# A change to a kernel

A Trainium2 kernel in Tile for eight cores. Each change is traced through the code before it is run; then its result is given, and at the end why.

## The inputs

From the reference program:

~~~python
kernel_name = 'mk_decoder_preln_d1_seqx_r4_a5c9f9'
~~~

The reference program's inputs, by name, type and shape, before any split over the cores:

~~~text
x: bfloat16 [16, 256, 256]
ctx_1024: bfloat16 [16, 256, 256]
L0_attn_w_qkv: bfloat16 [256, 768]
L0_attn_w_out: bfloat16 [256, 256]
L0_attn_b_out: bfloat16 [256]
L0_xattn_ln_media_w: bfloat16 [256]
L0_xattn_ln_media_b: bfloat16 [256]
L0_xattn_ln_lat_w: bfloat16 [256]
L0_xattn_ln_lat_b: bfloat16 [256]
L0_xattn_Wq: bfloat16 [256, 512]
L0_xattn_Wk: bfloat16 [256, 512]
L0_xattn_Wv: bfloat16 [256, 512]
L0_xattn_Wout: bfloat16 [512, 256]
L0_ffn_Wm: bfloat16 [256, 256]
L0_ffn_bm: bfloat16 [256]
L0_ffn_expert_emb: bfloat16 [32, 16]
L0_ffn_W1: bfloat16 [16, 32, 128]
L0_ffn_b1: bfloat16 [16, 128]
L0_ffn_W2: bfloat16 [16, 128, 32]
L0_ffn_b2: bfloat16 [16, 32]
L0_ffn_Wo: bfloat16 [256, 256]
L0_ffn_bo: bfloat16 [256]
~~~

## The kernel

This version passes the check below. Parts that the changes do not touch are left out, as marked.

~~~python
import contextlib
import itertools
import numpy as np
from concourse import bass, mybir
from concourse.kernels.custom_comms.operand import DstId, remote_transfer
from concourse.libnrt import (
    TRN2_NUM_CORES_PER_NODE as NODE,
    PhysicalAddress,
    get_dma_mask_from_physical,
    logical_to_physical_core_id,
)
BF = mybir.dt.bfloat16
F32 = mybir.dt.float32
ALU = mybir.AluOpType
ACTF = mybir.ActivationFunctionType
AX = mybir.AxisListType
EPS = 1e-5
RMAX = 1.0e18
RMIN = 1.0e-18
BIG = 1.0e9
def input_shard_spec():
    sh = (("core_a", "core_b", "hbm"), None, None)
    return {"x": sh, "ctx_1024": sh}
def _const_arrays():
    eye = np.ascontiguousarray((np.eye(128, dtype=np.float32).view(np.uint32) >> 16).astype(np.uint16))
    theta = (1.0 / 10000.0 ** (np.arange(0, 16, 2, dtype=np.float32) / np.float32(16))).astype(np.float32)
    ang = np.outer(np.concatenate([np.arange(j, 256, 2) for j in range(2)]).astype(np.float32), theta)
    d = np.arange(128) % 16
    cf = np.zeros((128, 88), np.float32)
    cf[:, 0:64] = eye.view(np.float32)
    cf[:, 64:80] = -1e-6 * np.arange(16)
    for h in range(8):
        cf[:, 80 + h] = np.arange(128) // 16 == h
    rt = np.zeros((128, 2, 256), np.float32)
    rt[:, 0] = np.cos(ang).T[d % 8]
    rt[:, 1] = np.sin(ang).T[d % 8] * np.where(d < 8, -1.0, 1.0)[:, None]
    ct = np.zeros((128, 256), np.float32)
    for hp in range(4):
        for e in range(16):
            a = e // 6
            ct[32 * hp + e, 32 * a:32 * a + 32] = 1.0
            ct[32 * hp + e, 96 + e] = 1.0
    sel = np.zeros((128, 4, 128), np.float32)
    for hp in range(4):
        sel[32 * hp:32 * hp + 32, hp] = ct[32 * hp:32 * hp + 32, 0:128]
    sel = np.ascontiguousarray((sel.reshape(128, 512).view(np.uint32) >> 16).astype(np.uint16))
    sa = np.zeros((128, 268), np.float32)
    sa[:, 0:256] = sel.view(np.float32)
    for e in range(16):
        for b in range(6):
            sa[96 + e, 256 + b] = 1.0 if e % 6 == b else 0.0
            sa[96 + e, 262 + b] = 0.0 if e % 6 == b else -BIG
    return cf, rt, sa
def kernel(tc, ins, outs):
    nc = tc.nc
# ... lines 56 to 59 left out
    with contextlib.ExitStack() as es:
        pool = lambda n, b, **k: es.enter_context(tc.tile_pool(name=n, bufs=b, **k))
        cp = pool("const", 1)
        wp = pool("work", 2)
# ... lines 64 to 66 left out
        def ps(g, shape, dt=F32):
            t = mmp.tile([128, 512], F32, name=f"mm{g}", tag=f"mm{g}")
            ap = t[:]
            if dt == BF:
                ap = ap.bitcast(BF)
            n = int(np.prod(shape[1:]))
            ap = ap[:, 0:n]
            if len(shape) == 3:
                ap = ap.rearrange("p (a b) -> p a b", a=shape[1])
            elif len(shape) == 4:
                ap = ap.rearrange("p (a b c) -> p a b c", a=shape[1], b=shape[2])
            return ap
        HM = 12
        def ring(pat, **k):
            return wp.tile([128, 1024], BF, name="hm", tag="hm", bufs=HM)[:].rearrange(pat, **k)
        def bg():
            return big.tile([128, 2, 512], F32, name="bgt", tag="bgt")
        def mm(out, l, r, start=True, stop=True):
            nc.tensor.matmul(out, l, r, start=start, stop=stop)
        def wload(name, src, shape, q=None):
            t = cp.tile(shape, BF, name=name)
            (q or nc.sync).dma_start(out=t[:], in_=src)
            return t
        cf = cp.tile([128, 88], F32, name="cf")
        rt = cp.tile([128, 2, 256], F32, name="rt")
        x_sb = [wload("x0", ins["x"][0].rearrange("(p j) d -> p j d", j=2), [128, 2, 256])]
        nc.scalar.dma_start(out=cf[:], in_=cf_d[:])
        wqkv = cp.tile([128, 2, 768], BF, name="wqkv")
# ... lines 95 to 99 left out
        ident = cf[:, 0:64].bitcast(BF)
        nhalf = cp.tile([128, 2], F32, name="nhalf")
        nc.gpsimd.memset(nhalf[:], -0.5)
        warm = cp.tile([128, 2], F32, name="warm")
        nc.scalar.activation(warm[:], nhalf[:], ACTF.Exp)
        zero = cp.tile([128, 512], BF, name="zero")
        nc.vector.memset(zero[:].bitcast(F32), 0.0)
        vec = cp.tile([128, 128], BF, name="vec")
        nc.gpsimd.memset(vec[:].bitcast(F32), 0.0)
        wout = wload("wout", ins["L0_attn_w_out"].rearrange("(c p) n -> p c n", p=128), [128, 2, 256], nc.scalar)
        bout = wload("bout", ins["L0_attn_b_out"][:].unsqueeze(0), [1, 256], nc.scalar)
        for i, n in enumerate(["L0_xattn_ln_media_w", "L0_xattn_ln_media_b", "L0_xattn_ln_lat_w", "L0_xattn_ln_lat_b", "L0_ffn_bm"]):
            nc.sync.dma_start(out=vec[2 * i:2 * i + 2, :], in_=ins[n].rearrange("(c p) -> c p", p=128))
        nc.sync.dma_start(out=vec[10:26, :], in_=ins["L0_ffn_b1"][:, :])
        wk = wload("wk", ins["L0_xattn_Wk"].rearrange("(c p) n -> p c n", p=128), [128, 2, 512])
        wv = wload("wv", ins["L0_xattn_Wv"].rearrange("(c p) n -> p c n", p=128), [128, 2, 512])
        wq = wload("wq", ins["L0_xattn_Wq"].rearrange("(c p) n -> p c n", p=128), [128, 2, 512])
        wo2 = wload("wo2", ins["L0_xattn_Wout"].rearrange("(c p) n -> p c n", p=128), [128, 4, 256])
        wm = wload("wm", ins["L0_ffn_Wm"].rearrange("(c p) n -> p c n", p=128), [128, 2, 256])
        sa = cp.tile([128, 268], F32, name="sa")
        selA = sa[:, 0:256].bitcast(BF).rearrange("p (h m) -> p h m", h=4)
        w1 = cp.tile([128, 2, 16, 128], BF, name="w1")
        w1m = cp.tile([128, 6, 128], BF, name="w1m")
        w2 = cp.tile([128, 6, 3, 32], BF, name="w2")
        b1r = cp.tile([128, 128], BF, name="b1r")
        embD = cp.tile([128, 64], BF, name="embD")
        b2bd = cp.tile([128, 128], BF, name="b2bd")
        def load_ffn():
            for t in (embD[:], b2bd[:], w1m[:].rearrange("p b i -> p (b i)")):
                nc.gpsimd.memset(t.bitcast(F32), 0.0)
            nc.gpsimd.memset(w2[:, 4:6, 2, :], 0.0)
            for a in range(4):
                nc.sync.dma_start(out=embD[32 * a:32 * a + 32, 16 * a:16 * a + 16], in_=ins["L0_ffn_expert_emb"][:, :])
            for a in range(2):
                nc.sync.dma_start(out=w1[32 * a:32 * a + 32, a], in_=ins["L0_ffn_W1"].rearrange("e d i -> d e i"))
            for a in range(3):
                n = min(6, 16 - 6 * a)
                nc.sync.dma_start(out=w2[:, 0:n, a, :], in_=ins["L0_ffn_W2"][6 * a:6 * a + n].rearrange("b i o -> i b o"))
            nc.sync.dma_start(out=sa[:], in_=sa_d[:])
            nc.sync.dma_start(out=b1r[96:112], in_=ins["L0_ffn_b1"][:, :])
            for a in range(3):
                n = min(6, 16 - 6 * a)
                nc.sync.dma_start(out=w1m[32 * a:32 * a + 32, 0:n], in_=ins["L0_ffn_W1"][6 * a:6 * a + n].rearrange("b d i -> d b i"))
            for a in range(4):
                nc.sync.dma_start(out=b2bd[32 * a + 16:32 * a + 32, 32 * a:32 * a + 32], in_=ins["L0_ffn_b2"][:, :])
        wo = cp.tile([128, 2, 256], BF, name="wo")
        bo = cp.tile([1, 256], BF, name="bo")
        va_ = [cp.tile([128, 2, 16, 17], BF, name=f"va{b}") for b in range(2)]
        xv_ = [cp.tile([128, 4, 8, 65], BF, name=f"xv{b}") for b in range(2)]
        RC = cp.tile([128, 2, 2, 24], F32, name="RC")
        ones = cp.tile([128, 1], BF, name="ones")
        ones_r = cp.tile([1, 128], BF, name="ones_r")
        vecT = cp.tile([128, 26], F32, name="vecT")
        b2T = cp.tile([128, 128], BF, name="b2T")
        b2wo = cp.tile([128, 2, 256], BF, name="b2wo")
        wr = ring("p (c n) -> p c n", c=2)
        for i in range(2):
            nc.scalar.copy(wr.rearrange("p c (h y d) -> p c h y d", y=2, d=8)[:, :, :, i, :], wqkv[:, :, 0:512].rearrange("p c (h y d) -> p c h y d", y=2, d=8)[:, :, :, 1 - i, :])
        def setup_x():
            pv = ps(0, [128, 128], BF)
            nc.tensor.transpose(pv, vec[:], ident)
            nc.vector.tensor_copy(vecT[:], pv[:, 0:26])
        def setup_ffn():
            nc.sync.dma_start(out=wo[:], in_=ins["L0_ffn_Wo"].rearrange("(c p) n -> p c n", p=128))
            nc.sync.dma_start(out=bo[:], in_=ins["L0_ffn_bo"][:].unsqueeze(0))
            for b in range(6):
                nc.gpsimd.tensor_scalar(w1m[96:112, b, :], b1r[96:112], sa[96:112, 256 + b:257 + b], sa[96:112, 262 + b:263 + b], op0=ALU.mult, op1=ALU.add)
            pb = ps(1, [128, 128], BF)
            nc.tensor.transpose(pb, b2bd[:], ident)
            nc.vector.tensor_copy(b2T[:], pb)
            pw = ps(1, [128, 2, 256])
            for c in range(2):
                mm(pw[:, c], b2T[:], wo[:, c, :])
            nc.vector.tensor_copy(b2wo[:], pw)
        def set_ones():
            for v in va_:
                nc.gpsimd.memset(v[:, :, :, 16:17], 1.0)
            for v in xv_:
                nc.gpsimd.memset(v[:, :, :, 64:65], 1.0)
            nc.gpsimd.memset(ones[:], 1.0)
            nc.gpsimd.memset(ones_r[:], 1.0)
        hmask = [ring("p (h t) -> p h t", h=4) for _ in range(2)]
        def set_hmask():
            for h in range(8):
                nc.gpsimd.tensor_copy(hmask[h // 4][:, h % 4], cf[:, 80 + h:81 + h].to_broadcast([128, 256]))
        def warm_up(n):
            t = ps(1, [128, 512])
            for _ in range(n):
                mm(t, zero[:, 0:128], zero[:])
        def stats(src, j, mv):
            st = wp.tile([128, 6], F32, name="st", tag="st", bufs=16)
            nc.vector.bn_stats(st[:], src)
            nc.vector.bn_aggr(mv[:, j, :], st[:])
        def ln_factor(mv, tag, double=False):
            ve = wp.tile([128, 2], F32, name="ve", tag="ve" + tag)
            nc.vector.tensor_scalar(ve[:], mv[:, :, 1], 1.0 + EPS if double else 1.0, EPS * EPS if double else EPS, op0=ALU.mult, op1=ALU.add)
            rs = wp.tile([128, 2], F32, name="rs", tag="rs" + tag)
            nc.gpsimd.tensor_tensor(rs[:], ve[:], nhalf[:, 0:2], op=ALU.pow)
            return mv, rs
        def ln_stats(src, tag, factor=True):
            mv = wp.tile([128, 2, 2], F32, name="mv", tag="mv" + tag)
            for j in range(2):
                stats(src[:, j, :], j, mv)
            return ln_factor(mv, tag) if factor else mv
        def ln_apply(b, src, st):
            mv, rs = st
            xn = wp.tile([128, 2, 256], BF, name="xn", tag="xn", bufs=6)
            for j in range(2):
                nc.vector.tensor_scalar(xn[:, j, :], src[:, j, :], mv[:, j, 0:1], rs[:, j:j + 1], op0=ALU.subtract, op1=ALU.mult)
            pt = ps(b, [128, 2, 256], BF)
            for c in range(2):
                for j in range(2):
                    nc.tensor.transpose(pt[:, c, 128 * j:128 * j + 128], xn[:, j, 128 * c:128 * c + 128], ident)
            return pt
        def run(*gens):
            for g in gens:
                for _ in g:
                    pass
        S = [dict() for _ in range(2)]
        def attn_norm(b):
            pt = ln_apply(b, x_sb[b][:], S[b]["st"])
            xnT = wp.tile([128, 2, 256], BF, name="xnT", tag="xnT")
            nc.scalar.copy(xnT[:], pt)
            S[b].update(xnT=xnT, qk=cp.tile([128, 2, 2, 256], BF, name=f"qk{b}"), qT=cp.tile([128, 2, 8, 256], BF, name=f"qT{b}"))
        def attn_qk(b, c2):
            xnT = S[b]["xnT"]
            if (b, c2) == (0, 0):
# ... lines 227 to 240 left out
        def attn_rope(b, c2):
            qk, qT = S[b]["qk"], S[b]["qT"]
            t1 = wp.tile([128, 2, 256], BF, name="t1", tag="t1")
            t2 = wp.tile([128, 2, 256], BF, name="t2", tag="t2")
# ... lines 245 to 251 left out
        def attn_v(b):
            xnT = S[b]["xnT"]
            pvv = ps(b, [128, 2, 256])
            for j in range(2):
                for c in range(2):
                    mm(pvv[:, j], xnT[:, c, 128 * j:128 * j + 128], wqkv[:, c, 512:768], c == 0, c == 1)
            (nc.scalar.copy if b else nc.vector.tensor_copy)(va_[b][:, :, :, 0:16], pvv.rearrange("p j (h d) -> p j h d", d=16))
        def new_P():
            return wp.tile([128, 8192], BF, name="P", tag="P")
        def attn_scores(b):
            P = S[b]["P"] = new_P()
# ... lines 263 to 273 left out
        def safe_block(b, s_ps, n, scale, dsts):
            nm = wp.tile([128, 1], F32, name="snm", tag="snm")
            nc.vector.tensor_reduce(nm[:], s_ps, axis=AX.X, op=ALU.max, negate=True)
            nc.vector.tensor_scalar(nm[:], nm[:], scale, None, op0=ALU.mult)
            e = wp.tile([128, 512], BF, name="sex", tag="sex", bufs=1)
            nc.scalar.activation(e[:, 0:n], s_ps, ACTF.Exp, bias=nm[:], scale=scale)
            pt = ps(b, [128, n], BF)
            for k in range(n // 128):
                nc.tensor.transpose(pt[:, 128 * k:128 * k + 128], e[:, 128 * k:128 * k + 128], ident)
            nc.vector.tensor_copy(dsts, pt.rearrange("p (k q) -> p k q", q=128))
        def attn_scores_safe(b):
            P = S[b]["P"] = new_P()
            qT, kT = S[b]["qT"], S[b]["qk"]
            Pv = P[:].rearrange("p (k h q) -> p k h q", k=2, h=16)
            for j in range(2):
                for h in range(16):
                    c = h // 8
                    sp = ps(b, [128, 256])
                    mm(sp, qT[:, c, h % 8, 128 * j:128 * j + 128], kT[:, c, 1, :])
                    safe_block(b, sp, 256, 0.25, Pv[:, :, h, 128 * j:128 * j + 128])
        def attn_out(b):
# ... lines 295 to 297 left out
            x1 = s["x1"] = rp.tile([128, 2, 256], F32, name="x1", tag="x1")
            os_, oTs = [], []
            for j in range(2):
# ... lines 301 to 309 left out
                o = wp.tile([128, 16, 16], BF, name="o", tag=f"o{b}")
# ... lines 311 to 313 left out
            for j in range(2):
# ... lines 315 to 317 left out
                oT = wp.tile([128, 2, 128], BF, name="oT", tag=f"oT{b}")
# ... lines 319 to 321 left out
            mv = s["zmv"] = wp.tile([128, 2, 2], F32, name="mv", tag="mvz")
# ... lines 323 to 330 left out
        def x_ctx(b, g):
# ... lines 332 to 347 left out
            nc.scalar.copy(xv[:, 0:2, :, 0:64], t[:].rearrange("p k (h d) -> p k h d", d=64))
        def x_k(b, half, m2, g=None, act=False):
            kv, xk = S[b]["kv"], S[b]["xk"]
            pk = ps(b if g is None else g, [128, 2, 256])
            for mi in range(2):
                m = 2 * m2 + mi
                for c in range(2):
                    mm(pk[:, mi, :], wk[:, c, 128 * m:128 * m + 128], kv[:, c, 256 * half:256 * half + 256], c == 0, c == 1)
            (nc.scalar.copy if act else nc.vector.tensor_copy)(xk[:, 2 * m2:2 * m2 + 2, 256 * half:256 * half + 256], pk)
        def x_v(b, half, g=None, act=False):
            kv, xv = S[b]["kv"], S[b]["xv"]
            for k2 in range(2):
                kt = 2 * half + k2
                pvv = ps(b if g is None else g, [128, 512])
                for c in range(2):
                    mm(pvv, kv[:, c, 128 * kt:128 * kt + 128], wv[:, c, :], c == 0, c == 1)
                (nc.scalar.copy if act else nc.vector.tensor_copy)(xv[:, kt, :, 0:64], pvv.rearrange("p (h d) -> p h d", d=64))
                yield
        def x_norm(b):
            s = S[b]
            st = ln_factor(s["zmv"], "z", True)
            yield
            pt = ln_apply(b, s["x1"][:], st)
            yield
            for c in range(2):
                nc.vector.tensor_scalar(s["kv"][:, c, 256:512], pt[:, c, :], vecT[:, 4 + c:5 + c], vecT[:, 6 + c:7 + c], op0=ALU.mult, op1=ALU.add)
            s["xq"] = ring("p (m t) -> p m t", m=4)
            yield
        def x_q(b, m2):
            kv, xq = S[b]["kv"], S[b]["xq"]
            pk = ps(b, [128, 2, 256])
            for mi in range(2):
                m = 2 * m2 + mi
                for c in range(2):
                    mm(pk[:, mi, :], wq[:, c, 128 * m:128 * m + 128], kv[:, c, 256:512], c == 0, c == 1)
            (nc.vector.tensor_copy if m2 or b else nc.scalar.copy)(xq[:, 2 * m2:2 * m2 + 2, :], pk)
        def x_scores(b, k2, m2):
            s = S[b]
            xk, xq = s["xk"], s["xq"]
            Pv = s["P"][:].rearrange("p (h k q) -> p h k q", h=8, k=4)
            for c in (2 * m2, 2 * m2 + 1):
                t = bg()
                for ki in range(2):
                    kt = 2 * k2 + ki
                    for r in range(2):
                        mm(t[:, r, 256 * ki:256 * ki + 256], xk[64 * r:64 * r + 64, c, 128 * kt:128 * kt + 128], xq[64 * r:64 * r + 64, c, :])
                nc.scalar.activation(Pv[:, 2 * c:2 * c + 2, 2 * k2:2 * k2 + 2, :].rearrange("p r k q -> p r (k q)"), t[:], ACTF.Exp, scale=0.125)
                yield
        def x_scores_safe(b):
            s = S[b]
            xk, xq = s["xk"], s["xq"]
            Pv = s["P"][:].rearrange("p (h k q) -> p h k q", h=8, k=4)
            for j in range(2):
                for h in range(8):
                    rows = slice(64 * (h % 2), 64 * (h % 2) + 64)
                    sp = ps(b, [128, 512])
                    mm(sp, xq[rows, h // 2, 128 * j:128 * j + 128], xk[rows, h // 2, :])
                    safe_block(b, sp, 512, 0.125, Pv[:, h, :, 128 * j:128 * j + 128])
        def x_out(b):
            s = S[b]
            xv, x1 = s["xv"], s["x1"]
            Pv = s["P"][:].rearrange("p (h k q) -> p h k q", h=8, k=4)
            x2 = s["x2"]
            o2 = [wp.tile([128, 8, 64], BF, name="xo", tag=f"xo{b}") for _ in range(2)]
            for hh in range(2):
                for j in range(2):
                    po = ps(b, [128, 4, 65])
                    for h4 in range(4):
                        h = 4 * hh + h4
                        for kt in range(4):
                            mm(po[:, h4, :], Pv[:, h, kt, 128 * j:128 * j + 128], xv[:, kt, h, :], kt == 0, kt == 3)
                        if h4 == 1:
                            yield
                    rc = RC[:, b, j, 16 + 4 * hh:20 + 4 * hh]
                    nc.vector.reciprocal(rc, po[:, :, 64])
                    nc.vector.tensor_tensor(o2[j][:, 4 * hh:4 * hh + 4, :], po[:, :, 0:64], rc.unsqueeze(2).to_broadcast([128, 4, 64]), op=ALU.mult)
                    yield
            oTs = []
            for j in range(2):
                pt2 = ps(b, [128, 4, 128], BF)
                for c in range(4):
                    nc.tensor.transpose(pt2[:, c, :], o2[j][:].rearrange("p h d -> p (h d)")[:, 128 * c:128 * c + 128], ident)
                oT = wp.tile([128, 4, 128], BF, name="xoT", tag=f"xoT{b}")
                nc.vector.tensor_copy(oT[:], pt2)
                oTs.append(oT)
                yield
            mv = s["fmv"] = wp.tile([128, 2, 2], F32, name="mv", tag="mvf")
            for j in range(2):
                py = ps(b, [128, 256])
                for c in range(4):
                    mm(py, oTs[j][:, c, :], wo2[:, c, :], c == 0, c == 3)
                nc.vector.tensor_tensor(x2[:, j, :], py, x1[:, j, :], op=ALU.add)
                stats(x2[:, j, :], j, mv)
                yield
        def bad_flag():
            rcf = RC[:].rearrange("p b j h -> p (b j h)")
            fx = wp.tile([128, 2], F32, name="fmx", tag="fmx")
            nc.vector.tensor_reduce(fx[:, 0:1], rcf, axis=AX.X, op=ALU.max)
            nc.vector.tensor_reduce(fx[:, 1:2], rcf, axis=AX.X, op=ALU.min)
            g1 = wp.tile([128, 1], F32, name="fg1", tag="fg1")
            nc.vector.tensor_scalar(g1[:], fx[:, 0:1], RMAX, None, op0=ALU.is_le)
            nc.vector.scalar_tensor_tensor(good[:], fx[:, 1:2].to_broadcast([128, 32]), RMIN, g1[:].to_broadcast([128, 32]), op0=ALU.is_ge, op1=ALU.mult)
            with tc.collective(replica_groups=[list(range(8))], shared_outs=[goods[:]], sems=1) as cc:
                inc = cc.remote_dma_broadcast_einops(goods[:], good[:], remote_sem=cc.sems[0], repeat="R p f -> S p R f")
                cc.wait_inc(cc.sems[0], inc, acquire=[goods[:]])
        def bad_sum():
            pf = ps(0, [128, 256])
            mm(pf[0:1, :], ones[:], goods[:].rearrange("p r f -> p (r f)"))
            ft = wp.tile([1, 1], F32, name="fft", tag="fft")
            nc.vector.tensor_reduce(ft[:], pf[0:1, :], axis=AX.X, op=ALU.add)
            nc.vector.tensor_scalar(fl[:], ft[:], 128.0 * 256 - 0.5, None, op0=ALU.is_lt)
        def rexp(x, tmp):
            nc.scalar.activation(x, x, ACTF.Tanh, scale=0.5)
            nc.vector.tensor_scalar(tmp, x, -1.0, 1.0, op0=ALU.mult, op1=ALU.add)
            nc.vector.reciprocal(tmp, tmp)
            nc.vector.scalar_tensor_tensor(x, x, 1.0, tmp, op0=ALU.add, op1=ALU.mult)
        def ffn_pre(b):
            s = S[b]
            st = ln_factor(s["fmv"], "f")
            yield
            pt = ln_apply(b, s["x2"][:], st)
            fT = wp.tile([128, 2, 256], BF, name="fT", tag="fT")
            nc.vector.tensor_copy(fT[:], pt)
            yield
            ph = ps(b, [128, 2, 256])
            for c2 in range(2):
                for c in range(2):
                    mm(ph[:, c2], wm[:, c, 128 * c2:128 * c2 + 128], fT[:, c, :], c == 0, c == 1)
            for c2 in range(2):
                nc.vector.tensor_scalar(s["hT"][:, c2, :], ph[:, c2], vecT[:, 8 + c2:9 + c2], None, op0=ALU.add)
            yield
        def new_R(bs):
            R = new_P()
            for i, b in enumerate(bs):
                S[b]["t4"] = R[:, 4096 * i:4096 * i + 2048].rearrange("p (h t) -> p h t", h=8)
                S[b]["ohT"] = R[:, 4096 * i + 2048:4096 * i + 3072].rearrange("p (c k t) -> p c k t", c=2, k=2)
                nc.gpsimd.memset(R[96:128, 4096 * i:4096 * i + 2048].bitcast(F32), float(np.array([0x3F803F80], np.uint32).view(np.float32)[0]))
        def ffn_route(b):
            s = S[b]
            hT, t4 = s["hT"], s["t4"]
            pl = ps(b, [128, 16, 16])
            for j in range(2):
                for c in range(2):
                    mm(pl[:, 8 * j + 4 * c:8 * j + 4 * c + 4, :].rearrange("p h e -> p (h e)"), hT[:, c, 128 * j:128 * j + 128], embD[:])
            t4v = t4.rearrange("p (c hp) t -> p hp c t", c=2)
            for hp in range(2 if b == 0 else 0, 4):
                for a in range(3):
                    nc.sync.dma_start(out=t4v[32 * a:32 * a + 32, hp], in_=hT[32 * hp:32 * hp + 32])
            B3 = [128, 16, 16]
            f32 = lambda n, shape: wp.tile(shape, F32, name=n, tag=n, bufs=1)
            L, Lm, E, Et = (f32(n, B3) for n in ("L", "Lm", "E", "Et"))
            mx, w, d, sm = f32("mx", [128, 2, 16]), f32("w", [128, 2, 16]), f32("d12", [128, 16]), f32("sm", [128, 16])
            U = wp.tile([128, 2, 16, 32], BF, name="U", tag="U", bufs=1)
            wide = lambda a: a.unsqueeze(2).to_broadcast(B3)
            nc.vector.tensor_tensor(L[:], pl, cf[:, 64:80].unsqueeze(1).to_broadcast(B3), op=ALU.add)
            nc.vector.tensor_reduce(mx[:, 0], L[:], axis=AX.X, op=ALU.max)
            nc.gpsimd.tensor_tensor(E[:], L[:], wide(mx[:, 0]), op=ALU.subtract)
            nc.vector.tensor_tensor(U[:, 0, :, 0:16], L[:], wide(mx[:, 0]), op=ALU.is_equal)
            nc.vector.scalar_tensor_tensor(Lm[:], U[:, 0, :, 0:16], -3.0e38, L[:], op0=ALU.mult, op1=ALU.add)
            nc.vector.tensor_reduce(mx[:, 1], Lm[:], axis=AX.X, op=ALU.max)
            nc.vector.tensor_tensor(d[:], mx[:, 1], mx[:, 0], op=ALU.subtract)
            rexp(E[:], Et[:])
            rexp(d[:], w[:, 1])
            nc.vector.tensor_tensor(U[:, 1, :, 0:16], Lm[:], wide(mx[:, 1]), op=ALU.is_equal)
            nc.vector.tensor_reduce(sm[:], E[:], axis=AX.X, op=ALU.add)
            nc.vector.reciprocal(w[:, 0], sm[:])
            nc.vector.tensor_tensor(w[:, 1], w[:, 0], d[:], op=ALU.mult)
            for k in range(2):
                nc.vector.tensor_tensor(U[:, k, :, 16:32], U[:, k, :, 0:16], wide(w[:, k]), op=ALU.mult)
            Uw = U[:, :, :, 16:32].rearrange("p k h e -> p (k h) e")
            if b == 0:
                nc.vector.tensor_tensor(s["wd"][:], U[:, 0, :, 16:32], U[:, 1, :, 16:32], op=ALU.add)
            nc.vector.tensor_reduce(s["wa"][:, :, 0:2], Uw[:, :, 0:12].rearrange("p h (a b) -> p h a b", b=6), axis=AX.X, op=ALU.add)
            nc.vector.tensor_reduce(s["wa"][:, :, 2], Uw[:, :, 12:16], axis=AX.X, op=ALU.add)
            s["U"] = U
        def ffn_turn(b):
            U, ohT = S[b]["U"], S[b]["ohT"]
            for hh in range(2):
                pu = ps(1, [128, 2, 256], BF)
                for k in range(2):
                    for j in range(2):
                        nc.tensor.transpose(pu[:, k, 128 * j:128 * j + 128], U[:, k, 8 * j + 4 * hh:8 * j + 4 * hh + 4, :].rearrange("p h e -> p (h e)"), ident)
                nc.vector.tensor_copy(ohT[:, hh], pu)
        def ffn_dense(b):
            s = S[b]
            hT, wd, cmb = s["hT"], s["wd"], s["cmb"]
            acc = wp.tile([128, 2, 4, 32], BF, name="acc", tag="acc", bufs=1)
            for g in range(4):
                y = [ps(b, [128, 4, 4, 32]) for _ in range(2)]
                for ei in range(4):
                    e = 4 * g + ei
                    t = bg()
                    for r in range(2):
                        mm(t[:, r, :], w1[:, r, e, :], hT[:].rearrange("p c t -> p (c t)"))
                    hm = ring("p (r c t) -> p r c t", r=2, c=2)
                    nc.scalar.activation(hm.rearrange("p r c t -> p r (c t)"), t[:], ACTF.Gelu, bias=vecT[:, 10 + e:11 + e])
                    for r in range(2):
                        for j in range(2):
                            for c in range(2):
                                mm(y[r][:, 2 * j + c, ei, :], hm[:, r, c, 128 * j:128 * j + 128], w2[:, e % 6, e // 6, :])
                    yield
                Ym = wp.tile([128, 2, 4, 4, 32], BF, name="Ym", tag="Ym")
                for r in range(2):
                    wv_ = wd[:].rearrange("p (jc hp) e -> p jc hp e", hp=4)[:, :, r, 4 * g:4 * g + 4]
                    nc.vector.tensor_tensor(Ym[:, r], y[r], wv_.unsqueeze(3).to_broadcast([128, 4, 4, 32]), op=ALU.mult)
                y1 = wp.tile([128, 2, 4, 2, 32], BF, name="y1", tag="y1")
                Yv, yv = Ym[:].rearrange("p r g e o -> p (r g) e o"), y1[:].rearrange("p r g e o -> p (r g) e o")
                nc.vector.tensor_tensor(yv, Yv[:, :, 0:2], Yv[:, :, 2:4], op=ALU.add)
                av = acc[:].rearrange("p r g o -> p (r g) o")
                if g == 0:
                    nc.vector.tensor_tensor(av, yv[:, :, 0], yv[:, :, 1], op=ALU.add)
                    continue
                y2 = wp.tile([128, 2, 4, 32], BF, name="y2", tag="y2", bufs=1)
                nc.vector.tensor_tensor(y2[:].rearrange("p r g o -> p (r g) o"), yv[:, :, 0], yv[:, :, 1], op=ALU.add)
                if g < 3:
                    nc.vector.tensor_tensor(acc[:], acc[:], y2[:], op=ALU.add)
                else:
                    nc.vector.tensor_tensor(cmb[:, :, 0:2, :].rearrange("p g r o -> p r g o"), acc[:], y2[:], op=ALU.add)
        def ffn_mask(b, p):
            X = wp.tile([128, 2, 2, 256], BF, name="X", tag="X")
            for hi in range(2):
                h = 2 * p + hi
                t = ps(0 if (b, p > 0) == (1, True) else 1, [128, 2, 256])
                mm(t.rearrange("p k t -> p (k t)"), selA[:, h % 4], S[b]["ohT"][:, h // 4].rearrange("p k t -> p (k t)"))
                nc.vector.tensor_tensor(X[:, hi], t, S[b]["t4"][:, h].unsqueeze(1).to_broadcast([128, 2, 256]), op=ALU.mult)
            return X
        def ffn_mid(b, p, X, bb):
            hm = ring("p (r n) -> p r n", r=2)
            t = bg()
            for hi in range(2):
                mm(t[:, hi, :], w1m[:, bb, :], X[:, hi].rearrange("p k t -> p (k t)"))
            nc.scalar.activation(hm, t[:], ACTF.Gelu)
            return hm
        def ffn_out(b, p, hm):
            wa, cmb = S[b]["wa"], S[b]["cmb"]
            Ym = wp.tile([128, 2, 2, 2, 96], BF, name="Ym", tag="Ym")
            n = 0
# ... lines 585 to 598 left out
            y1 = wp.tile([128, 2, 2, 96], BF, name="y1", tag="y1")
            nc.vector.tensor_tensor(y1[:], Ym[:, :, 0], Ym[:, :, 1], op=ALU.add)
            y2 = wp.tile([128, 2, 2, 32], BF, name="y2m", tag="y2m")
# ... lines 602 to 604 left out
            yield
        def ffn_weigh(b, p, hi, py, Ym):
            nc.vector.tensor_tensor(Ym[:, hi].rearrange("p k j (a o) -> p (k j) a o", o=32), py.rearrange("p k j (a o) -> p (k j) a o", o=32), S[b]["wa"][:].rearrange("p (kj h) a -> p h kj a", h=8)[:, 2 * p + hi].unsqueeze(3).to_broadcast([128, 4, 3, 32]), op=ALU.mult)
        def ffn_masked(seq, X, done, mid=None):
            out, late, end = iter(()), None, iter(())
            for i, (b, p) in enumerate(seq):
# ... lines 611 to 626 left out
            if late[0]:
                go(end)
            run(out, end)
        def ffn_tail(b):
            s = S[b]
            cmb, ohT, x2, ot = s["cmb"], s["ohT"], s["x2"], s["ot"]
            def start(pf, j):
                mm(pf, ones_r[:], bo[:], True, False)
                for k in range(2):
                    for c in range(2):
                        mm(pf, ohT[:, c, k, 128 * j:128 * j + 128], b2wo[:, c, :], False, False)
            if b:
                t = bg()
                pfs = [t[:, j, 0:256] for j in range(2)]
# ... lines 641 to 644 left out
            for j in range(2):
                pc = ps(b, [128, 2, 128], BF)
                for c in range(2):
                    nc.tensor.transpose(pc[:, c, :], cmb[:, 2 * j + c].rearrange("p h o -> p (h o)"), ident)
                cT = wp.tile([128, 2, 128], BF, name="cT", tag="cT", bufs=4)
# ... lines 650 to 662 left out
        again = nc.dram_tensor("again", [2, 7, 128, 512], BF, kind="Internal")
        good = cp.tile([128, 32], BF, name="good")
        fl = cp.tile([1, 1], mybir.dt.int32, name="ffl")
        goods = cp.tile([128, 8, 32], BF, name="goods")
        outv = outs[0].rearrange("(r b) (p j) d -> b j p r d", b=2, j=2)
        def arms():
            for arm in tc.SwitchCoreId([mybir.EngineType.Pool, mybir.EngineType.SP], n=2 * NODE):
                phys = [logical_to_physical_core_id(arm.logical % NODE - arm.logical % 8 + r, arm.node_id_4 & 1, trn_type="TRN2") for r in range(8)]
                rank = arm.logical % 8
                assert phys[rank] == arm.pa.phys
                yield rank, phys, [get_dma_mask_from_physical(p, phys[0]) for p in phys]
        def to_root(cc, rank, phys, masks, sem, src, dst):
            pa = PhysicalAddress.from_phys(phys[0])
            cc.remote_dma_fused([remote_transfer(
                dst_ids=[DstId(rid=pa.rid, pnc=pa.pnc)], dma_engine_mask=masks[rank], remote_sem=sem.sem, src=src, dst=dst)])
# ... lines 678 to 692 left out
        def gather_again(cc):
# ... lines 694 to 696 left out
            for rank, phys, masks in arms():
# ... lines 698 to 700 left out
                else:
                    cc.wait_inc(cc.sems[4], 2 * sum(bin(m).count("1") for m in masks[1:]), acquire=[again[:]])
                    for b in range(2):
                        nc.sync.dma_start(out=outs[0].rearrange("(r b) (p j) d -> b r p (j d)", b=2, j=2)[b, 1:8], in_=again[b])
        for b in range(2):
            S[b].update(
                ot=cp.tile([128, 2, 256], BF, name=f"ot{b}"),
                x2=cp.tile([128, 2, 256], F32, name=f"x2_{b}"),
                kv=cp.tile([128, 2, 512], BF, name=f"kv{b}"),
                xk=cp.tile([128, 4, 512], BF, name=f"xk{b}"),
                xv=xv_[b],
                hT=cp.tile([128, 2, 256], BF, name=f"hT{b}"),
                wd=cp.tile([128, 16, 16], BF, name="wd") if b == 0 else None,
                wa=cp.tile([128, 32, 3], F32, name=f"wa{b}"),
                cmb=cp.tile([128, 4, 4, 32], BF, name=f"cmb{b}"),
            )
        A, X, O, Z, V, U, F, Q = ({} for _ in range(8))
        for b in range(2):
            A[b], O[b], Z[b], U[b], F[b] = attn_scores(b), attn_out(b), x_norm(b), x_out(b), ffn_pre(b)
            X[b] = itertools.chain(*(x_scores(b, k2, m2) for m2 in range(2) for k2 in range(2)))
            V[b] = x_v(b, 1, act=b == 1)
            for c in range(2):
                Q[b, c] = attn_qk(b, c)
        def go(*steps):
            for g in steps:
                next(g, None)
# ... lines 727 to 754 left out
        C = [x_ctx(0, 1), x_ctx(1, 0)]
# ... lines 756 to 769 left out
        go(Z[1])
        go(X[0], X[0], C[1], X[0], X[0], C[1])
        run(Z[1])
        S[1]["P"] = new_P()
        x_q(1, 0)
        run(V[0])
        go(X[1], X[1])
        x_k(1, 1, 0)
        run(U[0])
        x_q(1, 1)
        go(X[1], X[1])
        x_k(1, 1, 1)
        run(X[1])
        run(F[0], V[1])
        load_ffn()
        for g in (A, X, O, Z, V):
            run(*g.values())
        run(U[0], F[0])
        new_R([0, 1])
        ffn_route(0)
        D = ffn_dense(0)
        go(D)
        run(U[1])
        ffn_turn(0)
        run(F[1])
        go(*[D] * 8)
        X0 = [ffn_mask(0, 1), ffn_mask(0, 3)]
        go(*[D] * 3)
        ffn_route(1)
        ffn_turn(1)
        run(D)
        setup_ffn()
        bad_flag()
        every = new_P()[:, 0:7168].rearrange("p (b r j d) -> p b r j d", b=2, r=7, j=2)
        with tc.collective(replica_groups=[list(range(8))], shared_outs=[every, again[:]], sems=5) as cc:
            def done(b):
                yield from ffn_tail(b)
                gather(cc, b)
            ffn_masked([(0, 1), (0, 3)] + [(1, p) for p in range(4)], X0, done, bad_sum)
            bad = nc.values_load(fl[:], min_val=0, max_val=1, skip_runtime_bounds_check_because="the flag is a comparison's result")
            with tc.If(bad != 0, preferred_fallthrough_block=False):
                for b in range(2):
                    attn_scores_safe(b)
                    run(attn_out(b), x_norm(b))
                    S[b]["P"] = new_P()
                    for m2 in range(2):
                        x_q(b, m2)
                        x_k(b, 1, m2)
                    x_scores_safe(b)
                    run(x_v(b, 1), x_out(b), ffn_pre(b))
                    new_R([b])
                    ffn_route(b)
                    ffn_turn(b)
                    if b == 0:
                        run(ffn_dense(0))
                    ffn_masked([(b, p) for p in range(4) if b or p % 2], [], ffn_tail)
                gather_again(cc)
~~~

## The check

Each version is built for the chip and then run in the instruction-level simulator with its race detector on. The run must end, and the outputs must be finite and agree with the reference within bounds. A version can fail by a data race, a semaphore race, a deadlock, NaN or inf, wrong values, a read of memory that it has not written, or a refusal by the build. The simulator fills memory that was never written with NaN and refuses most reads of bytes that still belong to an earlier tile. Tile gives a tile its slot at its first write; tiles of one tag take their slots in the order in which the code first writes them, while other ready work may be reordered; a deadlock over slots is found when the kernel is built.

## Change 1, to the kernel above

~~~diff
--- before.py
+++ after.py
@@ -34,22 +34,21 @@
     rt = np.zeros((128, 2, 256), np.float32)
     rt[:, 0] = np.cos(ang).T[d % 8]
     rt[:, 1] = np.sin(ang).T[d % 8] * np.where(d < 8, -1.0, 1.0)[:, None]
-    ct = np.zeros((128, 256), np.float32)
-    for hp in range(4):
-        for e in range(16):
-            a = e // 6
-            ct[32 * hp + e, 32 * a:32 * a + 32] = 1.0
-            ct[32 * hp + e, 96 + e] = 1.0
-    sel = np.zeros((128, 4, 128), np.float32)
-    for hp in range(4):
-        sel[32 * hp:32 * hp + 32, hp] = ct[32 * hp:32 * hp + 32, 0:128]
-    sel = np.ascontiguousarray((sel.reshape(128, 512).view(np.uint32) >> 16).astype(np.uint16))
-    sa = np.zeros((128, 268), np.float32)
-    sa[:, 0:256] = sel.view(np.float32)
+    ct = np.zeros((16, 128), np.float32)
+    for e in range(16):
+        a = e // 6
+        ct[e, 32 * a:32 * a + 32] = 1.0
+        ct[e, 96 + e] = 1.0
+    sel = np.zeros((128, 8, 128), np.float32)
+    for h in range(8):
+        sel[16 * h:16 * h + 16, h] = ct[0:16, 0:128]
+    sel = np.ascontiguousarray((sel.reshape(128, 1024).view(np.uint32) >> 16).astype(np.uint16))
+    sa = np.zeros((128, 524), np.float32)
+    sa[:, 0:512] = sel.view(np.float32)
     for e in range(16):
         for b in range(6):
-            sa[96 + e, 256 + b] = 1.0 if e % 6 == b else 0.0
-            sa[96 + e, 262 + b] = 0.0 if e % 6 == b else -BIG
+            sa[96 + e, 512 + b] = 1.0 if e % 6 == b else 0.0
+            sa[96 + e, 518 + b] = 0.0 if e % 6 == b else -BIG
     return cf, rt, sa
 def kernel(tc, ins, outs):
     nc = tc.nc
@@ -116,16 +115,16 @@
         wq = wload("wq", ins["L0_xattn_Wq"].rearrange("(c p) n -> p c n", p=128), [128, 2, 512])
         wo2 = wload("wo2", ins["L0_xattn_Wout"].rearrange("(c p) n -> p c n", p=128), [128, 4, 256])
         wm = wload("wm", ins["L0_ffn_Wm"].rearrange("(c p) n -> p c n", p=128), [128, 2, 256])
-        sa = cp.tile([128, 268], F32, name="sa")
-        selA = sa[:, 0:256].bitcast(BF).rearrange("p (h m) -> p h m", h=4)
+        sa = cp.tile([128, 524], F32, name="sa")
+        selA = sa[:, 0:512].bitcast(BF).rearrange("p (h m) -> p h m", h=8)
         w1 = cp.tile([128, 2, 16, 128], BF, name="w1")
         w1m = cp.tile([128, 6, 128], BF, name="w1m")
         w2 = cp.tile([128, 6, 3, 32], BF, name="w2")
         b1r = cp.tile([128, 128], BF, name="b1r")
         embD = cp.tile([128, 64], BF, name="embD")
-        b2bd = cp.tile([128, 128], BF, name="b2bd")
+        b2bd = cp.tile([128, 2, 128], BF, name="b2bd")
         def load_ffn():
-            for t in (embD[:], b2bd[:], w1m[:].rearrange("p b i -> p (b i)")):
+            for t in (embD[:], b2bd[:].rearrange("p c o -> p (c o)"), w1m[:].rearrange("p b i -> p (b i)")):
                 nc.gpsimd.memset(t.bitcast(F32), 0.0)
             nc.gpsimd.memset(w2[:, 4:6, 2, :], 0.0)
             for a in range(4):
@@ -140,18 +139,19 @@
             for a in range(3):
                 n = min(6, 16 - 6 * a)
                 nc.sync.dma_start(out=w1m[32 * a:32 * a + 32, 0:n], in_=ins["L0_ffn_W1"][6 * a:6 * a + n].rearrange("b d i -> d b i"))
-            for a in range(4):
-                nc.sync.dma_start(out=b2bd[32 * a + 16:32 * a + 32, 32 * a:32 * a + 32], in_=ins["L0_ffn_b2"][:, :])
+            for h in range(8):
+                nc.sync.dma_start(out=b2bd[16 * h:16 * h + 16, h // 4, 32 * (h % 4):32 * (h % 4) + 32], in_=ins["L0_ffn_b2"][:, :])
+            nc.sync.dma_start(out=bo[:], in_=ins["L0_ffn_bo"][:].partition_broadcast(128))
         wo = cp.tile([128, 2, 256], BF, name="wo")
-        bo = cp.tile([1, 256], BF, name="bo")
+        bo = cp.tile([128, 256], BF, name="bo")
         va_ = [cp.tile([128, 2, 16, 17], BF, name=f"va{b}") for b in range(2)]
         xv_ = [cp.tile([128, 4, 8, 65], BF, name=f"xv{b}") for b in range(2)]
         RC = cp.tile([128, 2, 2, 24], F32, name="RC")
         ones = cp.tile([128, 1], BF, name="ones")
         ones_r = cp.tile([1, 128], BF, name="ones_r")
         vecT = cp.tile([128, 26], F32, name="vecT")
-        b2T = cp.tile([128, 128], BF, name="b2T")
-        b2wo = cp.tile([128, 2, 256], BF, name="b2wo")
+        b2T = cp.tile([128, 2, 128], BF, name="b2T")
+        b2wo = cp.tile([128, 256], BF, name="b2wo")
         wr = ring("p (c n) -> p c n", c=2)
         for i in range(2):
             nc.scalar.copy(wr.rearrange("p c (h y d) -> p c h y d", y=2, d=8)[:, :, :, i, :], wqkv[:, :, 0:512].rearrange("p c (h y d) -> p c h y d", y=2, d=8)[:, :, :, 1 - i, :])
@@ -161,15 +161,15 @@
             nc.vector.tensor_copy(vecT[:], pv[:, 0:26])
         def setup_ffn():
             nc.sync.dma_start(out=wo[:], in_=ins["L0_ffn_Wo"].rearrange("(c p) n -> p c n", p=128))
-            nc.sync.dma_start(out=bo[:], in_=ins["L0_ffn_bo"][:].unsqueeze(0))
             for b in range(6):
-                nc.gpsimd.tensor_scalar(w1m[96:112, b, :], b1r[96:112], sa[96:112, 256 + b:257 + b], sa[96:112, 262 + b:263 + b], op0=ALU.mult, op1=ALU.add)
-            pb = ps(1, [128, 128], BF)
-            nc.tensor.transpose(pb, b2bd[:], ident)
+                nc.gpsimd.tensor_scalar(w1m[96:112, b, :], b1r[96:112], sa[96:112, 512 + b:513 + b], sa[96:112, 518 + b:519 + b], op0=ALU.mult, op1=ALU.add)
+            pb = ps(1, [128, 2, 128], BF)
+            for c in range(2):
+                nc.tensor.transpose(pb[:, c], b2bd[:, c], ident)
             nc.vector.tensor_copy(b2T[:], pb)
-            pw = ps(1, [128, 2, 256])
+            pw = ps(1, [128, 256])
             for c in range(2):
-                mm(pw[:, c], b2T[:], wo[:, c, :])
+                mm(pw, b2T[:, c], wo[:, c, :], c == 0, c == 1)
             nc.vector.tensor_copy(b2wo[:], pw)
         def set_ones():
             for v in va_:
@@ -380,7 +380,7 @@
                 m = 2 * m2 + mi
                 for c in range(2):
                     mm(pk[:, mi, :], wq[:, c, 128 * m:128 * m + 128], kv[:, c, 256:512], c == 0, c == 1)
-            (nc.vector.tensor_copy if m2 or b else nc.scalar.copy)(xq[:, 2 * m2:2 * m2 + 2, :], pk)
+            (nc.scalar.copy if m2 == b else nc.vector.tensor_copy)(xq[:, 2 * m2:2 * m2 + 2, :], pk)
         def x_scores(b, k2, m2):
             s = S[b]
             xk, xq = s["xk"], s["xq"]
@@ -473,14 +473,17 @@
             for c2 in range(2):
                 for c in range(2):
                     mm(ph[:, c2], wm[:, c, 128 * c2:128 * c2 + 128], fT[:, c, :], c == 0, c == 1)
-            for c2 in range(2):
-                nc.vector.tensor_scalar(s["hT"][:, c2, :], ph[:, c2], vecT[:, 8 + c2:9 + c2], None, op0=ALU.add)
+            nc.vector.tensor_scalar(s["hT"][:, 0, :], ph[:, 0], vecT[:, 8:9], None, op0=ALU.add)
+            if b:
+                nc.vector.tensor_scalar(s["hT"][:, 1, :], ph[:, 1], vecT[:, 9:10], None, op0=ALU.add)
+            else:
+                nc.scalar.activation(s["hT"][:, 1, :], ph[:, 1], ACTF.Identity, bias=vecT[:, 9:10])
             yield
         def new_R(bs):
             R = new_P()
             for i, b in enumerate(bs):
                 S[b]["t4"] = R[:, 4096 * i:4096 * i + 2048].rearrange("p (h t) -> p h t", h=8)
-                S[b]["ohT"] = R[:, 4096 * i + 2048:4096 * i + 3072].rearrange("p (c k t) -> p c k t", c=2, k=2)
+                S[b]["ohT"] = R[:, 4096 * i + 2048:4096 * i + 2816].rearrange("p (k t) -> p k t", k=3)
                 nc.gpsimd.memset(R[96:128, 4096 * i:4096 * i + 2048].bitcast(F32), float(np.array([0x3F803F80], np.uint32).view(np.float32)[0]))
         def ffn_route(b):
             s = S[b]
@@ -495,39 +498,51 @@
                     nc.sync.dma_start(out=t4v[32 * a:32 * a + 32, hp], in_=hT[32 * hp:32 * hp + 32])
             B3 = [128, 16, 16]
             f32 = lambda n, shape: wp.tile(shape, F32, name=n, tag=n, bufs=1)
-            L, Lm, E, Et = (f32(n, B3) for n in ("L", "Lm", "E", "Et"))
+            L, Lm, E = (f32(n, B3) for n in ("L", "Lm", "E"))
+            N, D, tp, tq = (f32(n, [128, 16, 8]) for n in ("N", "D", "tp", "tq"))
             mx, w, d, sm = f32("mx", [128, 2, 16]), f32("w", [128, 2, 16]), f32("d12", [128, 16]), f32("sm", [128, 16])
-            U = wp.tile([128, 2, 16, 32], BF, name="U", tag="U", bufs=1)
+            U, W = (wp.tile([128, 2, 16, 16], BF, name=n, tag=n, bufs=1) for n in "UW")
             wide = lambda a: a.unsqueeze(2).to_broadcast(B3)
             nc.vector.tensor_tensor(L[:], pl, cf[:, 64:80].unsqueeze(1).to_broadcast(B3), op=ALU.add)
             nc.vector.tensor_reduce(mx[:, 0], L[:], axis=AX.X, op=ALU.max)
             nc.gpsimd.tensor_tensor(E[:], L[:], wide(mx[:, 0]), op=ALU.subtract)
-            nc.vector.tensor_tensor(U[:, 0, :, 0:16], L[:], wide(mx[:, 0]), op=ALU.is_equal)
-            nc.vector.scalar_tensor_tensor(Lm[:], U[:, 0, :, 0:16], -3.0e38, L[:], op0=ALU.mult, op1=ALU.add)
+            nc.vector.tensor_tensor(U[:, 0], L[:], wide(mx[:, 0]), op=ALU.is_equal)
+            nc.vector.scalar_tensor_tensor(Lm[:], U[:, 0], -3.0e38, L[:], op0=ALU.mult, op1=ALU.add)
             nc.vector.tensor_reduce(mx[:, 1], Lm[:], axis=AX.X, op=ALU.max)
             nc.vector.tensor_tensor(d[:], mx[:, 1], mx[:, 0], op=ALU.subtract)
-            rexp(E[:], Et[:])
+            nc.scalar.activation(E[:], E[:], ACTF.Tanh, scale=0.5)
+            g = nc.gpsimd
+            g.tensor_tensor(tp[:], E[:, :, 0:8], E[:, :, 8:16], op=ALU.mult)
+            g.tensor_tensor(tq[:], E[:, :, 0:8], E[:, :, 8:16], op=ALU.add)
+            g.tensor_scalar(N[:], tp[:], -1.0, 1.0, op0=ALU.mult, op1=ALU.add)
+            g.tensor_tensor(tq[:], tp[:], tq[:], op=ALU.subtract)
+            g.tensor_scalar(D[:], tq[:], 1.0, None, op0=ALU.add)
+            for m in (4, 2, 1):
+                lo, hi = slice(0, m), slice(m, 2 * m)
+                g.tensor_tensor(tp[:, :, lo], N[:, :, lo], D[:, :, hi], op=ALU.mult)
+                g.tensor_tensor(tq[:, :, lo], N[:, :, hi], D[:, :, lo], op=ALU.mult)
+                g.tensor_tensor(N[:, :, lo], tp[:, :, lo], tq[:, :, lo], op=ALU.add)
+                g.tensor_tensor(D[:, :, lo], D[:, :, lo], D[:, :, hi], op=ALU.mult)
             rexp(d[:], w[:, 1])
-            nc.vector.tensor_tensor(U[:, 1, :, 0:16], Lm[:], wide(mx[:, 1]), op=ALU.is_equal)
-            nc.vector.tensor_reduce(sm[:], E[:], axis=AX.X, op=ALU.add)
-            nc.vector.reciprocal(w[:, 0], sm[:])
+            nc.vector.tensor_tensor(U[:, 1], Lm[:], wide(mx[:, 1]), op=ALU.is_equal)
+            nc.vector.reciprocal(sm[:], N[:, :, 0])
+            nc.vector.scalar_tensor_tensor(w[:, 0], D[:, :, 0], 0.5, sm[:], op0=ALU.mult, op1=ALU.mult)
             nc.vector.tensor_tensor(w[:, 1], w[:, 0], d[:], op=ALU.mult)
             for k in range(2):
-                nc.vector.tensor_tensor(U[:, k, :, 16:32], U[:, k, :, 0:16], wide(w[:, k]), op=ALU.mult)
-            Uw = U[:, :, :, 16:32].rearrange("p k h e -> p (k h) e")
-            if b == 0:
-                nc.vector.tensor_tensor(s["wd"][:], U[:, 0, :, 16:32], U[:, 1, :, 16:32], op=ALU.add)
-            nc.vector.tensor_reduce(s["wa"][:, :, 0:2], Uw[:, :, 0:12].rearrange("p h (a b) -> p h a b", b=6), axis=AX.X, op=ALU.add)
-            nc.vector.tensor_reduce(s["wa"][:, :, 2], Uw[:, :, 12:16], axis=AX.X, op=ALU.add)
+                nc.vector.tensor_tensor(W[:, k], U[:, k], wide(w[:, k]), op=ALU.mult)
+            (nc.gpsimd if b else nc.vector).tensor_tensor(s["wd"][:], W[:, 0], W[:, 1], op=ALU.add)
+            Ww = W[:].rearrange("p k h e -> p (k h) e")
+            nc.vector.tensor_reduce(s["wa"][:, :, 0:2], Ww[:, :, 0:12].rearrange("p h (a b) -> p h a b", b=6), axis=AX.X, op=ALU.add)
+            nc.vector.tensor_reduce(s["wa"][:, :, 2], Ww[:, :, 12:16], axis=AX.X, op=ALU.add)
             s["U"] = U
         def ffn_turn(b):
-            U, ohT = S[b]["U"], S[b]["ohT"]
-            for hh in range(2):
-                pu = ps(1, [128, 2, 256], BF)
-                for k in range(2):
-                    for j in range(2):
-                        nc.tensor.transpose(pu[:, k, 128 * j:128 * j + 128], U[:, k, 8 * j + 4 * hh:8 * j + 4 * hh + 4, :].rearrange("p h e -> p (h e)"), ident)
-                nc.vector.tensor_copy(ohT[:, hh], pu)
+            U, wd, ohT = S[b]["U"], S[b]["wd"], S[b]["ohT"]
+            pu = ps(1, [128, 3, 256], BF)
+            for k in range(3):
+                for j in range(2):
+                    src = U[:, k, 8 * j:8 * j + 8] if k < 2 else wd[:, 8 * j:8 * j + 8]
+                    nc.tensor.transpose(pu[:, k, 128 * j:128 * j + 128], src.rearrange("p h e -> p (h e)"), ident)
+            nc.vector.tensor_copy(ohT, pu)
         def ffn_dense(b):
             s = S[b]
             hT, wd, cmb = s["hT"], s["wd"], s["cmb"]
@@ -552,23 +567,27 @@
                     nc.vector.tensor_tensor(Ym[:, r], y[r], wv_.unsqueeze(3).to_broadcast([128, 4, 4, 32]), op=ALU.mult)
                 y1 = wp.tile([128, 2, 4, 2, 32], BF, name="y1", tag="y1")
                 Yv, yv = Ym[:].rearrange("p r g e o -> p (r g) e o"), y1[:].rearrange("p r g e o -> p (r g) e o")
-                nc.vector.tensor_tensor(yv, Yv[:, :, 0:2], Yv[:, :, 2:4], op=ALU.add)
+                q = nc.gpsimd if g < 3 else nc.vector
+                q.tensor_tensor(yv, Yv[:, :, 0:2], Yv[:, :, 2:4], op=ALU.add)
                 av = acc[:].rearrange("p r g o -> p (r g) o")
                 if g == 0:
-                    nc.vector.tensor_tensor(av, yv[:, :, 0], yv[:, :, 1], op=ALU.add)
+                    q.tensor_tensor(av, yv[:, :, 0], yv[:, :, 1], op=ALU.add)
                     continue
                 y2 = wp.tile([128, 2, 4, 32], BF, name="y2", tag="y2", bufs=1)
-                nc.vector.tensor_tensor(y2[:].rearrange("p r g o -> p (r g) o"), yv[:, :, 0], yv[:, :, 1], op=ALU.add)
+                q.tensor_tensor(y2[:].rearrange("p r g o -> p (r g) o"), yv[:, :, 0], yv[:, :, 1], op=ALU.add)
                 if g < 3:
-                    nc.vector.tensor_tensor(acc[:], acc[:], y2[:], op=ALU.add)
+                    q.tensor_tensor(acc[:], acc[:], y2[:], op=ALU.add)
                 else:
-                    nc.vector.tensor_tensor(cmb[:, :, 0:2, :].rearrange("p g r o -> p r g o"), acc[:], y2[:], op=ALU.add)
+                    q.tensor_tensor(cmb[:, :, 0:2, :].rearrange("p g r o -> p r g o"), acc[:], y2[:], op=ALU.add)
+        def add_bo(b):
+            for j in range(2):
+                nc.gpsimd.tensor_tensor(S[b]["x2"][:, j, :], S[b]["x2"][:, j, :], bo[:], op=ALU.add)
         def ffn_mask(b, p):
             X = wp.tile([128, 2, 2, 256], BF, name="X", tag="X")
             for hi in range(2):
                 h = 2 * p + hi
                 t = ps(0 if (b, p > 0) == (1, True) else 1, [128, 2, 256])
-                mm(t.rearrange("p k t -> p (k t)"), selA[:, h % 4], S[b]["ohT"][:, h // 4].rearrange("p k t -> p (k t)"))
+                mm(t.rearrange("p k t -> p (k t)"), selA[:, h], S[b]["ohT"][:, 0:2].rearrange("p k t -> p (k t)"))
                 nc.vector.tensor_tensor(X[:, hi], t, S[b]["t4"][:, h].unsqueeze(1).to_broadcast([128, 2, 256]), op=ALU.mult)
             return X
         def ffn_mid(b, p, X, bb):
@@ -631,10 +650,7 @@
             s = S[b]
             cmb, ohT, x2, ot = s["cmb"], s["ohT"], s["x2"], s["ot"]
             def start(pf, j):
-                mm(pf, ones_r[:], bo[:], True, False)
-                for k in range(2):
-                    for c in range(2):
-                        mm(pf, ohT[:, c, k, 128 * j:128 * j + 128], b2wo[:, c, :], False, False)
+                mm(pf, ohT[:, 2, 128 * j:128 * j + 128], b2wo[:], True, False)
             if b:
                 t = bg()
                 pfs = [t[:, j, 0:256] for j in range(2)]
@@ -710,7 +726,7 @@
                 xk=cp.tile([128, 4, 512], BF, name=f"xk{b}"),
                 xv=xv_[b],
                 hT=cp.tile([128, 2, 256], BF, name=f"hT{b}"),
-                wd=cp.tile([128, 16, 16], BF, name="wd") if b == 0 else None,
+                wd=cp.tile([128, 16, 16], BF, name=f"wd{b}"),
                 wa=cp.tile([128, 32, 3], F32, name=f"wa{b}"),
                 cmb=cp.tile([128, 4, 4, 32], BF, name=f"cmb{b}"),
             )
@@ -778,7 +794,7 @@
         run(U[0])
         x_q(1, 1)
         go(X[1], X[1])
-        x_k(1, 1, 1)
+        x_k(1, 1, 1, act=True)
         run(X[1])
         run(F[0], V[1])
         load_ffn()
@@ -786,18 +802,20 @@
             run(*g.values())
         run(U[0], F[0])
         new_R([0, 1])
-        ffn_route(0)
         D = ffn_dense(0)
         go(D)
+        ffn_route(0)
         run(U[1])
         ffn_turn(0)
         run(F[1])
-        go(*[D] * 8)
-        X0 = [ffn_mask(0, 1), ffn_mask(0, 3)]
-        go(*[D] * 3)
+        go(*[D] * 6)
         ffn_route(1)
         ffn_turn(1)
+        go(*[D] * 3)
+        X0 = [ffn_mask(0, 1), ffn_mask(0, 3)]
         run(D)
+        for b in range(2):
+            add_bo(b)
         setup_ffn()
         bad_flag()
         every = new_P()[:, 0:7168].rearrange("p (b r j d) -> p b r j d", b=2, r=7, j=2)
@@ -817,6 +835,7 @@
                         x_k(b, 1, m2)
                     x_scores_safe(b)
                     run(x_v(b, 1), x_out(b), ffn_pre(b))
+                    add_bo(b)
                     new_R([b])
                     ffn_route(b)
                     ffn_turn(b)
~~~

### Trace

1. The hunks, in the diff's order:
 - `_const_arrays`: `sel` becomes [128,8,128], `sa` 524 columns, masks move to columns 512 and 518.
 - Tiles: `sa` [128,524], `selA` with h=8, `b2bd` [128,2,128], `bo` [128,256], `b2T` [128,2,128], `b2wo` [128,256].
 - `load_ffn`: eight `b2bd` DMAs, and `bo` loaded by `partition_broadcast(128)`.
 - `setup_ffn`: two transposes, one accumulated product in tag mm1.
 - `x_q`, `ffn_pre` and `x_k(1,1,1,act=True)`: some PSUM evacuations change engine.
 - `new_R`: `ohT` is [128,3,256].
 - `ffn_route`: softmax sum as a fraction on GpSimd; new tiles N, D, tp, tq, W; `wd` for both b.
 - `ffn_turn`: six transposes in one mm1 tile. `ffn_dense`: reductions move to `q`. `add_bo` is new. `ffn_mask` and `ffn_tail` use the new layouts.
 - Main sequence: `D = ffn_dense(0); go(D)` moves above `ffn_route(0)`; later `go` counts are 6 and 3; X0 moves after `ffn_turn(1)`.

2. Does the selector agree with the new one-hot? `ffn_turn` transposes `U[:, k, 8 * j:8 * j + 8]`, so partition 16h+e holds head h, expert e. `sel[16 * h:16 * h + 16, h] = ct[0:16, 0:128]` has rows 16h..16h+15 for head h: h=0 rows 0-15, h=3 rows 48-63, h=7 rows 112-127. Other rows are zero. Columns 32a..32a+31 with a=e//6 and column 96+e match the old `ct`. In float words, 8*128 bf16 are 512 columns; masks at 512..517 and 518..523 end at 524. The readers in `setup_ffn` use 512+b and 518+b, so the indices agree.

3. Is the b2 path equal? `b2bd[16h+e, h//4, 32(h%4)+o] = b2[e,o]`. After the transpose, `b2T[32(h%4)+o, c, 16h+e]`. The product with `wo[:, c]` is summed over c with flags `c == 0, c == 1`; only c=h//4 contributes to row 16h+e. That yields sum over o of b2[e,o]·Wo[32h+o], right for `ohT[:, 2]`, the transposed `wd`. The memset covers both c before the DMAs. `pb` takes 512 bytes and `pw` 1 KiB, each within one 2 KiB bank.

4. Is the softmax fraction right? With a,b = tanh(x/2), (1+a)/(1-a)+(1+b)/(1-b) = 2(1-ab)/(1-a-b+ab). The code gives N = 1-ab, D = 1+(ab-(a+b)). For m=4,2,1, `tp`=N_lo·D_hi, `tq`=N_hi·D_lo, N_lo is their sum, then D_lo·D_hi; D_lo is overwritten only after `tq` has read it. The sum is 2N/D, and `w[:, 0]` = 0.5·D/N is its inverse. D stays between 1 and 2^16, and the maximum has tanh 0, so N is positive. No NaN arises.

5. Engines and operands. GpSimd cannot touch PSUM, as the Trainium skill states in its PSUM rules. The operands of its new instructions, E, N, D, tp, tq, W, wd, Ym, y1, y2, acc, x2, bo, are all SBUF tiles. The ScalarE additions read `ph[:, 1]` or `pk` in PSUM and write SBUF. `pu` [128,3,256] bf16 is 1536 bytes, inside one bank; `ohT` has 768 elements in 2048..2816 of the 4096 share.

6. `bo` and x2: `add_bo` follows `run(F[1])`, so both layer norms have read x2 already. In the safe branch `x_out` rewrites x2 and `add_bo(b)` follows `ffn_pre(b)`, so the bias enters once. Part of `ffn_tail` is left out; the printed part names x2, and the bias matmul is gone from `start`. `start` still opens with True.

7. Space: `sa` adds 1024 bytes, `wd1` 512, N/D/tp/tq 2048 less Et's 1024; U plus W equal the old U; b2bd and b2T add 512 and b2wo saves 512. Growth is about 2.5 KiB. The pool lines are partly left out, so no total can be formed.

8. The moved `go(D)`. The first resume of `ffn_dense(0)` runs `y = [ps(b, [128, 4, 4, 32]) for _ in range(2)]`, two tiles of tag mm0, each 512 fp32, a full bank. In e=0 both are first written: `mm(y[r][:, 2 * j + c, ei, :], ...)` for r=0 and r=1. Then it yields. Its inputs `hT`, `w1`, `w2` and `vecT` are already written, and wd is not read yet, so at first sight the early step is harmless.

9. What holds the two mm0 slots? Their reader is `nc.vector.tensor_tensor(Ym[:, r], y[r], wv_...)`, after e=3, where `wv_` is a view of `wd`. So both are released only after `wd` is written. wd(0) is written in `ffn_route(0)` from W, which comes from L and from `pl`.

10. Which slot does `pl` need? `pl = ps(b, [128, 16, 16])` with b=0 is tag mm0 again, now written in code order after y[0] and y[1]. Before the change `ffn_route(0)` came first: pl was read by the add into L and released, then y took the slots. Now, with two slots, pl waits for y[0] or y[1]; they wait for the Ym product; that waits for wd; wd waits for L, which waits for pl. Reordering ready work cannot help, since first writes of one tag keep their order.

11. Has mm0 two slots? The pool lines 64 to 66 are left out. PSUM has 8 banks per partition. A `bgt` tile takes 2 banks and each mm tile 1; the printed lines show tags mm0 and mm1. With two bgt slots, 4 banks remain, two per tag. Three per tag would leave only one bgt slot, serialising matmuls with the activations of `x_scores`. The printed uses fit two: while y is held, `ffn_turn`, `ffn_mask(0, ...)` and `setup_ffn` name tag 1 explicitly, and in the old order no mm0 tile is taken between dense steps. This is an inference, the one weak link.

12. The remaining places. `ffn_route(1)` takes `pl` from mm1, with `U[1]`, `ffn_turn(0)` and `F[1]` finished; no such cycle. After 1+6 steps dense is in group 1, and after three more in group 2; wd(0) serves all groups. U with `bufs=1` is read by `ffn_turn(0)` before `ffn_route(1)` rewrites it. X0 has two slots of tag X, as before.

13. Weighing. The arithmetic, layouts and new operands close. The moved first dense step closes a ring over the mm0 slots: y, wd, pl, y. Given two slots it is met on every schedule, when the kernel is built, ahead of any numerical result. With a third slot the version would probably pass. The forecast is a slot deadlock.

Verdict before the run: it deadlocks (chance of passing: 24 in 100).

### Result

The version deadlocked.

~~~text
concourse.bass_interp.DeadlockException: Deadlock detected!
Tile mm0_1069 (needed by I-1070, InstMatmult from kernel.py::84) is waiting for a slot of tag 'mm0' (without tag= or offset=, a tile's tag is its name) of pool 'mm' (bufs=2); all of that tag's slots are held by mm0_1054, mm0_1055.
If the tiles on a line above must be live at the same time, raise bufs= for their tag or give some of them another tag.
Core 0, ins I-1071, InstMatmult from kernel.py::84 deadlocked waiting for instruction I-1070, InstMatmult from kernel.py::84 to start in instruction I-1071
Core 0, ins I-1072, InstMatmult from kernel.py::84 deadlocked waiting for instruction I-1070, InstMatmult from kernel.py::84 to start in instruction I-1072
Core 0, ins I-1093, InstTensorTensor from kernel.py::506 deadlocked waiting for instruction I-1070, InstMatmult from kernel.py::84 to complete in instruction I-1093
Core 0, ins I-1093, InstTensorTensor from kernel.py::506 deadlocked waiting for instruction I-1071, InstMatmult from kernel.py::84 to complete in instruction I-1093
Core 0, ins I-1093, InstTensorTensor from kernel.py::506 deadlocked waiting for instruction I-1073, InstMatmult from /o
~~~

## Trying a fix

Steps 9 to 11 found it: mm0_1054 and mm0_1055 are the two `y` tiles, mm0_1069 is `pl`, I-1070 its first matmul, and bufs=2 confirms the count. One cure is to keep `pl` off tag mm0; mm1 leaves the early `go(D)` in place.

~~~diff
--- before.py
+++ after.py
@@ -489,5 +489,5 @@
             s = S[b]
             hT, t4 = s["hT"], s["t4"]
-            pl = ps(b, [128, 16, 16])
+            pl = ps(1, [128, 16, 16])
             for j in range(2):
                 for c in range(2):
~~~

In mm1 `pl` waits only for earlier tiles whose readers do not need `wd`. The add into `L` then frees it, `wd` is written and both `y` tiles are released. `ffn_turn`, `U[1]`, `F[1]` and `X0` also use mm1, so no later mm0 request falls between dense steps; `ffn_route(1)` is unchanged. The risks are a fault that the deadlock hid, in the left-out `ffn_tail` lines or in the rounding of the softmax fraction. A pass is likely. Chance of passing: 83 in 100.

The patched version passed the check.

The run confirms that `pl` in mm1 breaks the ring and that no fault in the code it ran was hidden behind the deadlock; it was not run on a chip. It tests no other hunk alone. The patch cures the fault and keeps the early `go(D)`. It gives up the separate slots: `pl` of `ffn_route(0)` now shares mm1 with `U[1]` and `ffn_turn(0)`. Another place to mend was the order of the two calls, at the cost of the early step.

## Why change 1 failed

The deciding rule stands under the check: tiles of one tag are first written in code order, so reordering ready work cannot put `pl` ahead of the two `y` tiles.

In the passing kernel `ffn_route(0)` stood before `go(D)`: `pl` was written, read into `L` and could free its slot before `y` needed both.

On a chip. The build stops while the instructions are being ordered, so no program exists and nothing reaches a chip.

The trace in hindsight. The forecast of a slot deadlock was right. Steps 8 to 10 decided it.

Step 11 has one false part: "while y is held, `ffn_turn`, `ffn_mask(0, ...)` and `setup_ffn` name tag 1". `setup_ffn()` is called after `run(D)`, whose last group has already issued the reads of `y`, so it is no evidence about held slots. The other two calls do stand between dense steps.

The slot count in step 11 was an inference over the left-out pool lines, and the message settles it. Step 7 formed no space total for the same reason; the pass of the patched version, which allocates the same SBUF tiles, leaves no space fault there.

To carry over. When a generator's first step is moved ahead of the code that produces one of its later inputs, list the slots that step takes and holds until that input comes, and check that they leave enough free slots of each tag that the producer uses.
